# A change to a kernel

A Trainium2 kernel in raw Bass. Each change is traced through the code before it is run; then its result is given, and at the end why.

## The inputs

From the reference program:

~~~python
kernel_name = 'mk_xattn_seq_d4_seqx_r8_858b66'
~~~

The reference program's inputs, by name, type and shape:

~~~text
x: float32 [1, 1024, 128]
ctx_1024: float32 [1, 6404, 128]
mask_1x1xSxS_bk0: bool [1, 1, 1024, 1024]
L0_xattn_attn_norm_w: float32 [128]
L0_xattn_to_qkv_w: float32 [128, 3072]
L0_xattn_to_out_w: float32 [1024, 128]
L0_xattn_persist_mem: float32 [16, 16, 64]
L0_xattn_mem_pool_norm_w: float32 [128]
L0_xattn_to_mem_tokens_w: float32 [128, 128]
L0_xattn_ff_norm_w: float32 [128]
L0_xattn_ff_w1: float32 [128, 682]
L0_xattn_ff_b1: float32 [682]
L0_xattn_ff_w2: float32 [341, 128]
L0_xattn_ff_b2: float32 [128]
L1_xattn_Wq: float32 [128, 128]
L1_xattn_bq: float32 [128]
L1_xattn_Wk: float32 [128, 128]
L1_xattn_bk: float32 [128]
L1_xattn_Wv: float32 [128, 128]
L1_xattn_bv: float32 [128]
L1_xattn_Wo: float32 [128, 128]
L1_xattn_bo: float32 [128]
L1_xattn_W1: float32 [128, 512]
L1_xattn_b1: float32 [512]
L1_xattn_W2: float32 [512, 128]
L1_xattn_b2: float32 [128]
L2_xattn_Wq: float32 [128, 128]
L2_xattn_Wk: float32 [128, 128]
L2_xattn_Wv: float32 [128, 128]
L2_xattn_Wo: float32 [128, 128]
L2_xattn_bo: float32 [128]
L2_xattn_ln_gamma: float32 [128]
L2_xattn_ln_beta: float32 [128]
L3_xattn_sa_wq: float32 [128, 128]
L3_xattn_sa_bq: float32 [128]
L3_xattn_sa_wk: float32 [128, 128]
L3_xattn_sa_bk: float32 [128]
L3_xattn_sa_wv: float32 [128, 128]
L3_xattn_sa_bv: float32 [128]
L3_xattn_sa_wo: float32 [128, 128]
L3_xattn_sa_bo: float32 [128]
L3_xattn_ca_wq: float32 [128, 128]
L3_xattn_ca_bq: float32 [128]
L3_xattn_ca_wk: float32 [128, 128]
L3_xattn_ca_bk: float32 [128]
L3_xattn_ca_wv: float32 [128, 128]
L3_xattn_ca_bv: float32 [128]
L3_xattn_ca_wo: float32 [128, 128]
L3_xattn_ca_bo: float32 [128]
L3_xattn_ff_w1: float32 [128, 512]
L3_xattn_ff_b1: float32 [512]
L3_xattn_ff_w2: float32 [512, 128]
L3_xattn_ff_b2: float32 [128]
L3_xattn_ln1_g: float32 [128]
L3_xattn_ln1_b: float32 [128]
L3_xattn_ln2_g: float32 [128]
L3_xattn_ln2_b: float32 [128]
L3_xattn_ln3_g: float32 [128]
L3_xattn_ln3_b: float32 [128]
~~~

## The kernel

This version passes the check below. Parts that the changes do not touch are left out, as marked.

~~~python
from contextlib import ExitStack
import numpy as np
import concourse.bass as bass
from concourse import mybir
F32 = mybir.dt.float32
BF16 = mybir.dt.bfloat16
U8 = mybir.dt.uint8
ACT = mybir.ActivationFunctionType
ALU = mybir.AluOpType
AX = mybir.AxisListType
P = 128
N = 1024
C = 128
H = 16
HD = C // H
M = 6404
TPI = 4
NPART = 3
NTILE = -(-M // P)
LAST_KEYS = M - (NTILE - 1) * P
CHUNK = 512
NCHUNK = -(-M // CHUNK)
K_RUNS = (3, 2, 1)
NTERM = sum(K_RUNS)
RUN_ROW = [1 + HD * sum(K_RUNS[:p]) for p in range(NPART)]
NR = 1 + NTERM * HD
VC = 3 * HD + 1
QT = N // P
HALF = 512
KRING = 3
KEY_DMAS = 16 * NPART
WV = HD + 1
# ... lines 33 to 44 stand in the diff
SCALE = 1.0 / np.sqrt(np.float32(HD))
DH = 64
SEG = 64
NEX = 32
WK = NEX + P
DFF = 341
FFT = [(0, 128), (128, 128), (256, 85)]
FF = 512
RMS_EPS = 1.1920929e-07
LN_EPS = 1e-05
# ... lines 55 to 63 left out
class Core:
    def __init__(self, nc, ctx):
        self.nc = nc
        self.ctx = ctx
        self.count = 0
# ... lines 69 to 75 left out
    def name(self, text):
        self.count += 1
        return f"{text}_{self.count}"
def scope_tools(k, ctx):
    nc = k.nc
    def sb(text, shape, dt=F32):
        return ctx.enter_context(nc.sbuf_tensor(k.name(text), shape, dt))
    def ps(text, shape):
        return ctx.enter_context(nc.psum_tensor(k.name(text), shape, F32))
    def sem(text):
        k.phase_sems.append(ctx.enter_context(nc.semaphore(k.name(text))))
        return k.phase_sems[-1]
# ... lines 88 to 98 left out
def linear(k, pieces, evacuate, on="vector", beside=None, beside_vector=None):
    nc = k.nc
    with ExitStack() as ctx:
        sb, ps, sem = scope_tools(k, ctx)
# ... lines 103 to 108 left out
        def _(pe):
            for n, (rows, cols, pairs) in enumerate(pieces):
                if n >= 4:
                    pe.wait_ge(bank_free, base + n - 3)
                for i, (w, a) in enumerate(pairs):
                    mm = pe.matmul(banks[n % 4][0:rows, 0:cols], w, a, start=(i == 0), stop=(i == len(pairs) - 1))
                mm.then_inc(product_ready, 1)
        def take(eng):
            for n, (rows, cols, _) in enumerate(pieces):
                eng.wait_ge(product_ready, base + n + 1)
                evacuate(eng, n, banks[n % 4][0:rows, 0:cols]).then_inc(bank_free, 1)
# ... lines 120 to 138 left out
        _, _, sem = scope_tools(k, ctx)
# ... lines 140 to 160 left out
def rms_norm(k, x, w, out, squares, root, n=N):
    nc = k.nc
    width = min(n, HALF)
    parts = range(n // width)
    with ExitStack() as ctx:
        _, ps, sem = scope_tools(k, ctx)
        bank = [ps("mean", [P, HALF]) for _ in parts]
# ... lines 168 to 179 left out
        def _(act):
            for c in parts:
                act.activation(cols(squares, c, width), cols(x, c, width), ACT.Square).then_inc(squared, 1)
# ... lines 183 to 187 left out
        def _(dve):
            for c in parts:
                dve.wait_ge(root_ready, c + 1)
                dve.reciprocal(cols(root, c, width), cols(root, c, width)).then_inc(inverted, 1)
# ... lines 192 to 194 left out
def layer_norm(k, x, g, b, out, centred, root, beside=None):
    nc = k.nc
    with ExitStack() as ctx:
        sb, ps, sem = scope_tools(k, ctx)
        bank = [ps("mean", [P, HALF]) for _ in range(2)]
# ... lines 200 to 214 left out
        def _(pe):
            for c in range(2):
                pe.matmul(bank[c][:], k.mean_w[:], cols(x, c), start=True, stop=True).then_inc(mean_ready, 1)
# ... lines 218 to 233 left out
        def _(dve):
            for c in range(2):
                dve.wait_ge(mean_ready, c + 1)
                dve.tensor_tensor(cols(centred, c), cols(x, c), bank[c][:], ALU.subtract).then_inc(centred_ready, 1)
# ... lines 238 to 243 left out
def load_everything(k, d):
    nc = k.nc
    sb, _, _ = scope_tools(k, k.ctx)
# ... lines 247 to 252 left out
    k.ident_b = sb("ident_b", [P, P], BF16)
# ... lines 254 to 257 left out
    with ExitStack() as ctx:
        _, _, sem = scope_tools(k, ctx)
# ... lines 260 to 269 left out
        def _(dve):
# ... lines 271 to 274 left out
            dve.tensor_copy(k.ident_b[:], k.ident[:]).then_inc(constant, 1)
# ... lines 276 to 293 left out
    sb, _, _ = scope_tools(k, k.ctx)
# ... lines 295 to 298 left out
        sb, _, _ = scope_tools(k, lctx)
# ... lines 300 to 310 left out
        sb, _, _ = scope_tools(k, lctx)
# ... lines 312 to 355 left out
        sb, ps, sem = scope_tools(k, ctx)
# ... lines 357 to 391 left out
def windowed_attention(k, qp, kp, v_tok, v_ext, mask):
    nc = k.nc
    with ExitStack() as ctx:
        sb, ps, sem = scope_tools(k, ctx)
# ... lines 396 to 400 left out
        pr = sb("probs", [P, QT, WK])
        pn = sb("probs_normed", [P, 2, QT, WK])
        nmax = sb("neg_max", [P, 2, QT])
# ... lines 404 to 407 left out
        scores_ready = sem("scores_ready")
        masked_ready = sem("masked_ready")
        max_ready = sem("max_ready")
        exp_ready = sem("exp_ready")
# ... lines 412 to 419 left out
        def _(pe):
            def scores(h):
# ... lines 422 to 424 left out
                for t in range(QT):
                    q = qp[r, h // 2, P * t:P * (t + 1)]
                    mm = pe.matmul(score[:, t, 0:WK], q, kp[r, h // 2, t, :], start=True, stop=True)
                mm.then_inc(scores_ready, 1)
            def turn(h, c):
# ... lines 430 to 433 left out
                for t in range(4):
                    pe.transpose(pt_tok[:, P * t:P * (t + 1)], pn[:, h % 2, 4 * c + t, NEX:WK], k.ident[:])
                    mm = pe.transpose(pt_ext[0:NEX, P * t:P * (t + 1)], pn[:, h % 2, 4 * c + t, 0:NEX], k.ident[:])
                mm.then_inc(turned, 1)
            def values(h, c):
                rows = slice(DH * (h % 2), DH * (h % 2 + 1))
# ... lines 440 to 514 left out
        sb, _, _ = scope_tools(k, lctx)
# ... lines 516 to 543 left out
        sb, ps, sem = scope_tools(k, ctx)
        bank = [ps("q_product", [P, HALF]) for _ in range(2)]
# ... lines 546 to 590 left out
def key_value_terms(k, src, tk, ni, wk, bk, wv, bv_row, k_parts, vb, qb, q_parts,
# ... lines 592 to 594 left out
    with ExitStack() as ctx:
        sb, ps, sem = scope_tools(k, ctx)
# ... lines 597 to 647 left out
        def _(pe):
            for c in range(ni):
# ... lines 650 to 654 left out
                for t in range(TPI):
                    o = cw * c + tk * t
                    mm = pe.matmul(vps[c % 2][0:tk, C * t:C * (t + 1)], src[:, o:o + tk], wv, start=True, stop=True)
# ... lines 658 to 725 left out
def clear_self_rows(k, kb, qb):
    with ExitStack() as ctx:
        _, _, sem = scope_tools(k, ctx)
        cleared = sem("cleared")
# ... lines 730 to 735 left out
def self_attention(k, tk, ni, kb, qb, vb, k_parts, o_raw, mask):
# ... lines 737 to 739 left out
    with ExitStack() as ctx:
        sb, ps, sem = scope_tools(k, ctx)
        sc_bank = [ps("scores", [P, HALF]) for _ in range(2)]
        mx_bank = [ps("max_scores", [P, 2, HALF]) for _ in range(2)]
        acc = ps("values_sum", [P, HALF])
        small = ps("small", [P, HALF])
        pr = sb("probs", [P, 2 * TPI, HALF])
        pr_low = sb("probs_low", [P, 2 * TPI, HALF], BF16)
        mx = sb("chunk_max", [P, 2 * ni * QT])
        nmax = sb("neg_max", [P, QT], BF16)
        keys_loaded = sem("keys_loaded")
        scores_ready = sem("scores_ready")
        exp_ready = sem("exp_ready")
        low_pool = sem("low_pool")
        low_dve = sem("low_dve")
        tile_used = sem("tile_used")
        max_scores = sem("max_scores")
        max_taken = sem("max_taken")
        head_max = sem("head_max")
# ... lines 759 to 784 left out
        def _(sp):
            def load(h, at):
                for p, run_length in enumerate(K_RUNS):
                    rows = RUN_ROW[p]
                    sp.dma_start(kb[rows:rows + HD * run_length, bass.ds(at, nk)],
                                 k_parts[bass.ds(h, 1), 0:run_length].rearrange("o p d n -> (o p d) n"))\
                      .then_inc(keys_loaded, 16)
            for h in range(KRING):
                load(h, h * nk)
                sp.wait_ge(keys_loaded, KEY_DMAS * (h + 1))
            with sp.Fori(KRING, H) as h:
                at = sp.snap((h % KRING) * nk)
                scored = sp.snap((h - KRING + 1) * (2 * TPI * ni))
                sp.wait_ge(scores_ready, scored)
                load(h, at)
            sp.wait_ge(keys_loaded, KEY_DMAS * H)
        @block.tensor
        def _(pe):
            def max_chunk(h, i, n0, units):
                kof = pe.snap((h % KRING) * nk + i * cw)
                qof = pe.snap(h * N)
                for u in units:
                    n = n0 + u
                    if not (isinstance(n, int) and n < 2):
                        pe.wait_ge(max_taken, n - 1)
                    for v in range(2):
                        t = 2 * u + v
                        out = mx_bank[u % 2][:, v, 0:cw]
                        mm = pe.matmul(out, qb[:, bass.ds(qof + t * P, P)], kb[:, bass.ds(kof, cw)],
                                       start=True, stop=False)
                        mm = pe.matmul(out, k.ident_b[:], mask[0][:, bass.ds(i * cw + t * nk, cw)],
                                       start=False, stop=True)
                    mm.then_inc(max_scores, 1)
            def values(tile, slot, first_tile=False, last_tile=False):
# ... lines 819 to 822 left out
                for t in range(QT):
                    half = 2 * slot + t // 4
# ... lines 825 to 828 left out
                    mm = pe.matmul(out, pr_low[0:tk, half, a:a + P], v, start=False, stop=last_tile,
                                   skip_group_check=True)
                mm.then_inc(tile_used, 1)
            def turn_max(h, part):
                pe.wait_ge(head_max, h + 1)
                if not (isinstance(h, int) and h == 0 and part == 0):
                    pe.wait_ge(max_in_q, 2 * h + part)
                for t in range(4):
                    mm = pe.matmul(small[0:1, P * t:P * (t + 1)], nmax[:, 4 * part + t:4 * part + t + 1], k.ident_b[:],
                                   start=True, stop=True)
                mm.then_inc(max_turned, 1)
            def body(h, i, first, last, ahead):
# ... lines 841 to 845 left out
                for j in range(TPI):
                    for c in range(2):
                        n = 2 * TPI * g + 2 * j + c
                        if not (isinstance(n, int) and n < 2):
                            pe.wait_ge(exp_ready, n - 1)
                        mm = pe.matmul(sc_bank[c][0:tk, :], kb[:, bass.ds(kof + j * tk, tk)],
                                       qb[:, bass.ds(qof + c * HALF, HALF)], start=True, stop=False)
                        mm = pe.matmul(sc_bank[c][0:tk, :], k.ident_b[:],
                                       mask[1][:, bass.ds((i * TPI + j) * N + c * HALF, HALF)],
                                       start=False, stop=True)
                        mm.then_inc(scores_ready, 1)
                    if ahead and not (last and ends(h)):
                        if last:
                            if j == 0:
                                pe.wait_ge(keys_loaded, KEY_DMAS * (h + 3))
# ... lines 861 to 871 left out
            pe.wait_ge(keys_loaded, KEY_DMAS)
# ... lines 873 to 875 left out
            pe.wait_ge(keys_loaded, KEY_DMAS * 2)
# ... lines 877 to 883 left out
        def _(act):
# ... lines 885 to 888 left out
            def body(h, i, first, last, ahead):
                g = h * ni + i
                g = g if isinstance(g, int) else act.snap(g)
                for j in range(TPI):
                    tile = TPI * g + j
                    for c in range(2):
                        act.wait_ge(scores_ready, 2 * TPI * g + 2 * j + c + 1)
                        if c == 0 and not (isinstance(tile, int) and tile < TPI):
                            act.wait_ge(tile_used, tile - TPI + 1)
                        act.activation(pr[0:tk, 2 * j + c, :], sc_bank[c][0:tk, :], ACT.Exp).then_inc(exp_ready, 1)
# ... lines 899 to 904 left out
        def _(pool):
            def body(h, i, first, last, ahead):
# ... lines 907 to 909 left out
                for j in range(TPI):
                    pool.wait_ge(exp_ready, 2 * TPI * g + 2 * j + 1)
# ... lines 912 to 915 left out
        def _(dve):
            def take_max(n, slot, i, u):
                dve.wait_ge(max_scores, n + 1)
                dve.tensor_reduce(mx[:, bass.ds(slot * (ni * QT) + i * QT + 2 * u, 2)], mx_bank[u % 2][:, :, 0:cw],
                                  AX.X, ALU.max).then_inc(max_taken, 1)
            def head_maximum(h, taken):
                dve.wait_ge(max_taken, taken)
                if not (isinstance(h, int) and h == 0):
                    dve.wait_ge(max_turned, 2 * h)
                slot = h % 2 if isinstance(h, int) else dve.snap(h % 2)
                dve.tensor_reduce(nmax[:], mx[:, bass.ds(slot * (ni * QT), ni * QT)].rearrange("p (i t) -> p t i", t=QT),
                                  AX.X, ALU.max, negate=True).then_inc(head_max, 1)
            def take_acc(h):
                dve.wait_ge(tile_used, (h + 1) * (TPI * ni))
                copy = dve.tensor_copy(o_raw[:, bass.ds(h * (QT * VC), QT * VC)], acc[:, 0:QT * VC])
                copy.then_inc(acc_taken, 1)
            def low_part(tiles_before, slot, of_last_head=False):
                dve.wait_ge(exp_ready, 2 * tiles_before + 2)
                if of_last_head:
                    half, a = 2 * slot, HALF // 2
                    dve.tensor_tensor(pr_low[0:tk, half, a:HALF], pr[0:tk, half, a:HALF], high(half, a, HALF),
                                      ALU.subtract)
                half = 2 * slot + 1
                dve.tensor_tensor(pr_low[0:tk, half, 0:HALF], pr[0:tk, half, 0:HALF], high(half, 0, HALF),
                                  ALU.subtract).then_inc(low_dve, 1)
            def body(h, i, first, last, ahead):
# ... lines 942 to 945 left out
                for j in range(TPI):
# ... lines 947 to 950 left out
                    if ahead and not (last and ends(h)):
                        hm, im = (h + 2, 0) if last else (h + 1, i + 1)
                        slot = hm % 2 if isinstance(hm, int) else dve.snap(hm % 2)
# ... lines 954 to 963 left out
def normalised_output(k, o_raw, out_t, any_key):
    nc = k.nc
    with ExitStack() as lctx:
        sb, _, _ = scope_tools(k, lctx)
# ... lines 968 to 972 left out
        seen = any_key[:].unsqueeze(1).to_broadcast([P, H, QT])
# ... lines 974 to 981 left out
        with ExitStack() as ctx:
            _, ps, sem = scope_tools(k, ctx)
            bank = [ps("turned", [P, HALF]) for _ in range(2)]
            turned = sem("turned")
            copied = sem("copied")
# ... lines 987 to 993 left out
            def _(act):
                for c in range(2):
                    act.wait_ge(turned, 4 * (c + 1))
                    act.activation(cols(out_t, c), bank[c][:], ACT.Copy).then_inc(copied, 1)
def head_rows(half):
    return slice(64 * half, 64 * half + KROWS)
def score_rows(half):
    return slice(64 * half, 64 * half + KROWS + 1)
def key_terms(k, wk, bk, kb, qb, q_parts, k_parts):
    nc = k.nc
    with ExitStack() as ctx:
        sb, ps, sem = scope_tools(k, ctx)
        bank = [ps("k_product", [P, CHUNK]) for _ in range(3)]
# ... lines 1007 to 1017 left out
        def width(c):
            return min(CHUNK, M - CHUNK * c)
        @block.gpsimd
        def _(pool):
            for half in range(2):
                pool.memset(kb[64 * half + 32:64 * half + 64, :].bitcast(F32), PAIR_OF_ONES).then_inc(ones, 1)
            pool.wait_ge(ones, 2)
        @block.tensor
        def _(pe):
            for c in range(NCHUNK):
                if c >= 3:
                    pe.wait_ge(rest_ready, c - 2)
                pe.matmul(bank[c % 3][:, 0:width(c)], wk, k.ctx_t[:, CHUNK * c:CHUNK * c + width(c)],
                          start=True, stop=True).then_inc(product, 1)
        @block.scalar
        def _(act):
            def middle_part(c):
                act.wait_ge(rest_ready, c + 1)
                act.activation(part[:, 1, c % 3, 0:width(c)], rest[:, c % 3, 0:width(c)], ACT.Copy).then_inc(middle, 1)
            for c in range(NCHUNK):
                act.wait_ge(product, c + 1)
                if c >= 3:
                    act.wait_ge(stored[c % 3], 16 * NPART * (c // 3))
                src = bank[c % 3][:, 0:width(c)]
                if bk is None:
                    act.activation(part[:, 0, c % 3, 0:width(c)], src, ACT.Copy).then_inc(high, 1)
                else:
                    act.activation(part[:, 0, c % 3, 0:width(c)], src, ACT.Identity, bias=bk).then_inc(high, 1)
                if c >= 1:
                    middle_part(c - 1)
            middle_part(NCHUNK - 1)
        @block.vector
        def _(dve):
            def low_part(c):
                dve.wait_ge(middle, c + 1)
                dve.tensor_tensor(part[:, 2, c % 3, 0:width(c)], rest[:, c % 3, 0:width(c)],
                                  part[:, 1, c % 3, 0:width(c)], ALU.subtract).then_inc(low, 1)
            for c in range(NCHUNK):
# ... lines 1056 to 1058 left out
                src, first = bank[c % 3][:, 0:width(c)], part[:, 0, c % 3, 0:width(c)]
                if bk is None:
                    dve.tensor_tensor(rest[:, c % 3, 0:width(c)], src, first, ALU.subtract).then_inc(rest_ready, 1)
                else:
                    dve.scalar_tensor_tensor(out=rest[:, c % 3, 0:width(c)], in0=src, scalar=bk, in1=first,
# ... lines 1064 to 1066 left out
            low_part(NCHUNK - 1)
        @block.sync
        def _(sp):
            for half in range(2):
                for p in range(NPART):
                    for r in range(K_RUNS[p]):
                        row = 64 * half + FIRST_ROW[p] + HD * r
                        sp.dma_start(qb[row:row + HD, 0:H * HALF].rearrange("r (h n) -> r h n", h=H),
                                     q_parts[:, p, :, HALF * half:HALF * (half + 1)].rearrange("h d n -> d h n"))\
                          .then_inc(fetched, 16)
            for c in range(NCHUNK):
                sp.wait_ge(high, c + 1)
                sp.wait_ge(middle, c + 1)
                sp.wait_ge(low, c + 1)
                for p in range(NPART):
                    sp.dma_start(k_parts[:, p, :, CHUNK * c:CHUNK * c + width(c)], part[:, p, c % 3, 0:width(c)])\
                      .then_inc(stored[c % 3], 16)
# ... lines 1084 to 1111 stand in the diff
        sb, ps, sem = scope_tools(k, ctx)
        sc = ps("scores", [P, 3, HALF])
        mxb = ps("max_scores", [P, 2, 2, CHUNK])
        acc = ps("values_sum", [P, HALF])
# ... lines 1116 to 1121 stand in the diff
        v_ones = sem("v_ones")
        keys_loaded = [sem("keys_loaded") for _ in range(KRING)]
# ... lines 1124 to 1138 stand in the diff
        @block.sync
        def _(sp):
            def load_keys(h):
                for half in range(2):
                    for p, run_length in enumerate(K_RUNS):
                        row = 64 * half + FIRST_ROW[p]
                        sp.dma_start(keys(slice(row, row + HD * run_length), h, 0, M),
# ... lines 1146 to 1159 stand in the diff
            load_keys(0)
            load_keys(1)
            max_rows(0)
# ... lines 1163 to 1169 stand in the diff
                if h + 1 < H:
                    max_rows(h + 1)
            store_values(H - 1)
            for b in range(2):
# ... lines 1174 to 1191 stand in the diff
                if c < NCHUNK - 1:
                    for t in range(4):
                        o = CHUNK * c + P * t
                        mm = pe.matmul(sc[:, c % 3, P * t:P * (t + 1)], k.ctx_t[:, o:o + P], wv, start=True, stop=True)
                else:
                    o = CHUNK * c
                    for t in range(2):
                        pe.matmul(sc[:, c % 3, P * t:P * (t + 1)], k.ctx_t[:, o + P * t:o + P * (t + 1)], wv,
                                  start=True, stop=True)
                    for half in range(2):
# ... lines 1202 to 1254 stand in the diff
                values(i)
        @block.scalar
        def _(act):
            def place(dst_rows, t0, count, src):
                return act.activation(vb[dst_rows, :, t0:t0 + count, 0:HD].rearrange("p h t d -> p t h d"),
                                      src.rearrange("p (t h d) -> p t h d", t=count, h=H), ACT.Copy)
            for c in range(NCHUNK - 1):
                act.wait_ge(v_product, c + 1)
                place(slice(0, P), 4 * c, 4, sc[:, c % 3, :]).then_inc(v_copied, 1)
            c = NCHUNK - 1
            act.wait_ge(v_product, NCHUNK)
            place(slice(0, P), 4 * c, 2, sc[:, c % 3, 0:2 * P])
# ... lines 1267 to 1296 stand in the diff
                dve.wait_ge(tile_used, NTILE * (h + 1))
                if h >= 2:
# ... lines 1299 to 1314 stand in the diff
        sb, _, sem = scope_tools(k, ctx)
        sums = sb("sums", [P, N])
        totals = sb("totals", [P, N])
        fetched = [sem("fetched") for _ in range(4)]
        inverted = sem("inverted")
        scaled = sem("scaled")
        block = open_phase(k, ctx)
        @block.sync
        def _(sp):
            for b in range(4):
                sp.dma_start(cols(totals, b, QBLOCK),
                             o_whole[:, 32 * b + HD:32 * b + WV, :].to_broadcast([H, HD, QBLOCK])).then_inc(fetched[b], 16)
                sp.dma_start(cols(sums, b, QBLOCK), o_whole[:, 32 * b:32 * b + HD, :]).then_inc(fetched[b], 16)
        @block.vector
        def _(dve):
# ... lines 1330 to 1332 left out
            for b in range(4):
# ... lines 1334 to 1336 left out
                if bv is not None:
# ... lines 1338 to 1340 left out
    sb, _, _ = scope_tools(k, ctx)
# ... lines 1342 to 1348 left out
        sb, _, _ = scope_tools(k, lctx)
# ... lines 1350 to 1356 left out
        linear(k, [(P, HALF, [(w2[:, g, :], hid[:, g, HALF * c:HALF * (c + 1)]) for g in range(FF // P)])
                   for c in range(2)],
               lambda e, n, b: e.scalar_tensor_tensor(out=cols(k.x, n), in0=b, scalar=b2, in1=cols(k.x, n),
                                                      op0=ALU.add, op1=ALU.add))
def project_residual(k, o_t, w, b):
    linear(k, halves(P, w, o_t), lambda e, n, bank: e.scalar_tensor_tensor(
        out=cols(k.x, n), in0=bank, scalar=b, in1=cols(k.x, n), op0=ALU.add, op1=ALU.add))
def program(nc, d, out):
    with ExitStack() as ctx:
        k = Core(nc, ctx)
# ... lines 1367 to 1373 stand in the diff
        sb, _, _ = scope_tools(k, ctx)
        kb = k.key_ring
        qb = k.queries
        hn = sb("normed", [P, N])
        o_t = hn
        def attend(prefix, src, w, bq, bk, bv, then=lambda: None):
            with ExitStack() as c2:
# ... lines 1381 to 1387 stand in the diff
        with ExitStack() as c2:
            weights = []
            attend("L1_xattn_", k.x, ("Wq", "Wk", "Wv"), v["L1_xattn_bq"], v["L1_xattn_bk"], v["L1_xattn_bv"],
                   then=lambda: weights.append(load_ffn(k, c2, "ff1", d["ff_w1_1"], d["ff_b1_1"], d["ff_w2_1"])))
            project_residual(k, o_t, k.w["L1_xattn_Wo"], v["L1_xattn_bo"])
            ffn(k, k.x, weights[0], v["L1_xattn_b2"], gelu=True)
        attend("L2_xattn_", k.x, ("Wq", "Wk", "Wv"), None, None, None)
        project_residual(k, o_t, k.w["L2_xattn_Wo"], v["L2_xattn_bo"])
        with ExitStack() as c2:
# ... lines 1397 to 1416 left out
            vb = s2("values", [P, H, QT, VC], BF16)
            o_raw = s2("o_raw", [P, H * QT * VC])
            clear_self_rows(k, kb, qb)
            query_terms(k, hn, k.w["L3_xattn_sa_wq"], v["L3_xattn_sa_bq"], q_parts)
            key_value_terms(k, hn, P, 2, k.w["L3_xattn_sa_wk"], v["L3_xattn_sa_bk"], k.w["L3_xattn_sa_wv"],
                            d["bv_sa"], k_self, vb, qb, q_parts,
                            beside_vector=lambda dve: dve.tensor_reduce(any_key[:], bytes_qk[:], AX.X, ALU.max))
            self_attention(k, P, 2, kb, qb, vb, k_self, o_raw, (m_qk, m_kq))
# ... lines 1425 to 1430 left out
        with ExitStack() as c2:
            weights = []
            attend("L3_xattn_", hn, ("ca_wq", "ca_wk", "ca_wv"), v["L3_xattn_ca_bq"], v["L3_xattn_ca_bk"], v["L3_xattn_ca_bv"],
                   then=lambda: weights.append(load_ffn(k, c2, "ff3", d["ff_w1_3"], d["ff_b1_3"], d["ff_w2_3"])))
# ... lines 1435 to 1501 left out
~~~

## The check

Each version is built for the chip and then run in the instruction-level simulator with its race detector on. The run must end, and the outputs must be finite and agree with the reference within bounds. A version can fail by a data race, a semaphore race, a deadlock, NaN or inf, wrong values, a read of memory that it has not written, or a refusal by the build. The simulator fills memory that was never written with NaN and refuses most reads of bytes that still belong to an earlier tile.

## Change 1, to the kernel above

~~~diff
--- before.py
+++ after.py
@@ -33,12 +33,22 @@
 KROWS = NTERM * HD
 FIRST_ROW = [HD * sum(K_RUNS[:p]) for p in range(NPART)]
 HEAD_SLOTS = 2 * (NTILE - 1) + 1
-HEAD_UNITS = 4 * NCHUNK
-NOPS = 2 * (H * HEAD_SLOTS // 3) + (1 if H * HEAD_SLOTS % 3 else 0)
+HELP_CHUNKS = 8
+HELPS = 2 * HELP_CHUNKS
+HELP_AT = [4, 11, 18, 25, 32]
+EXP_TRIPLES = -(-HEAD_SLOTS // 3)
+TRIPLES = EXP_TRIPLES + len(HELP_AT)
+FIRST_OPS = 2 * len(HELP_AT) + 2
+NOPS = 2 * TRIPLES * (H - 1) - 1 + 2 * EXP_TRIPLES - 1
+HEAD_UNITS = 4 * NCHUNK - HELP_CHUNKS
+TURN_AFTER = 2
+NENTRY = H * (HEAD_UNITS + 1)
 RING = 15
 HOLD = 6
-LEAD = 12
+LEAD = 6
 QBLOCK = 256
+HELP_FOLDS = HELP_CHUNKS - 1 + 2
+HEAD_MAX_AT = 34
 LAG = 2
 BIG = 1.0e30
 PAIR_OF_ONES = float(np.uint32(0x3F803F80).view(np.float32))
@@ -1084,28 +1094,71 @@
             for b in range(3):
                 sp.wait_ge(stored[b], 16 * NPART * len(range(b, NCHUNK, 3)))
             sp.wait_ge(fetched, 16 * 2 * NTERM)
-def slots_through(op):
-    return 3 * ((op + 1) // 2) + (2 if op % 2 == 0 else 0)
-def op_of_slot(g):
-    return 2 * (g // 3) + (1 if g % 3 == 2 else 0)
-def slots_of_op(op):
-    return range(slots_through(op) - (2 if op % 2 == 0 else 1), slots_through(op))
-def tiles_in(slots):
-    return NTILE * (slots // HEAD_SLOTS) + (slots % HEAD_SLOTS) // 2
-def units_through(op):
-    return min(H * HEAD_UNITS, HEAD_UNITS + LEAD + -(-HEAD_UNITS * slots_through(op - op % 2) // HEAD_SLOTS))
+def op_number(h, triple, odd):
+    return 2 * TRIPLES * h + 2 * triple + odd - (1 if h == H - 1 else 0)
+def op_place(n):
+    h = min(n // (2 * TRIPLES), H - 1)
+    if n >= op_number(H - 1, 0, 0):
+        h = H - 1
+    at = n - op_number(h, 0, 0)
+    return h, at // 2, at % 2
+def triple_of_exp(h, e):
+    if h == H - 1:
+        return e
+    return e + sum(1 for at in HELP_AT if at <= e + HELP_AT.index(at))
+def exps_before(h, triple):
+    if h == H - 1:
+        return triple
+    return triple - sum(1 for at in HELP_AT if at < triple)
+def op_of_slot(h, x):
+    return op_number(h, triple_of_exp(h, x // 3), 1 if x % 3 == 2 else 0)
+def exp_slots(h, triple, odd):
+    if h < H - 1 and triple in HELP_AT:
+        return range(0)
+    x = 3 * exps_before(h, triple)
+    return range(x + 2, min(x + 3, HEAD_SLOTS)) if odd else range(x, x + 2)
+def helps_of(h, triple, odd):
+    if h < H - 1 and triple in HELP_AT:
+        i = 1 + 3 * HELP_AT.index(triple)
+        return h + 1, (range(i + 2, i + 3) if odd else range(i, i + 2))
+    if h < H - 2 and triple == TRIPLES - 1 and odd:
+        return h + 2, range(0, 1)
+    return None
+def first_help(p):
+    if p == 0:
+        return 0, range(0, 1)
+    if p == FIRST_OPS - 1:
+        return 1, range(0, 1)
+    i = 1 + 3 * ((p - 1) // 2)
+    return 0, (range(i, i + 2) if p % 2 == 1 else range(i + 2, i + 3))
+def entries_through(n):
+    last = NENTRY if n > op_number(H - 2, HEAD_MAX_AT, 1) else NENTRY - 1
+    return min(last, HEAD_UNITS + LEAD + -(-(HEAD_UNITS + 1) * (n + 1) // (2 * TRIPLES)))
+def max_entry(w):
+    if w < HEAD_UNITS:
+        return 0, w
+    h, v = (w - HEAD_UNITS) // (HEAD_UNITS + 1) + 1, (w - HEAD_UNITS) % (HEAD_UNITS + 1)
+    if h == H or v == TURN_AFTER:
+        return h - 1, None
+    return h, (v if v < TURN_AFTER else v - 1)
+def unit_of(v):
+    tiles = QT // 2 - 1
+    if v < tiles * HELP_CHUNKS:
+        return v // tiles, 1 + v % tiles
+    v -= tiles * HELP_CHUNKS
+    return HELP_CHUNKS + v // 4, v % 4
 def tiles_through():
     done, total = [], 0
-    for op in range(NOPS):
-        if op % 2 == 1 and op >= 3:
-            slots = slots_through(op - 2)
-            ready = tiles_in(slots)
-            if slots % HEAD_SLOTS < HOLD:
-                ready = min(ready, NTILE * (slots // HEAD_SLOTS))
+    for n in range(NOPS):
+        if n >= 3 and op_place(n)[2] == 1:
+            h, triple, odd = op_place(n - 2)
+            slots = exp_slots(h, triple, odd)
+            x = slots[-1] + 1 if slots else 3 * exps_before(h, triple)
+            ready = NTILE * h + (NTILE if x >= HEAD_SLOTS else x // 2 if x >= HOLD else 0)
             total = max(total, min(ready, total + 2))
         done.append(total)
     return done
-def cross_attention(k, kb, qb, vb, k_parts, nm, o_whole, wv):
+def cross_attention(k, kb, qb, vb, k_parts, o_whole, wv):
     nc = k.nc
     tiles_by = tiles_through()
     with ExitStack() as ctx:
@@ -1116,6 +1169,8 @@
         pr = sb("probs", [P, RING, HALF])
         mx = sb("chunk_max", [P, 2, NCHUNK, 2, QT // 2])
         nmax = sb("neg_max", [P, QT], BF16)
+        nrow = sb("neg_max_rows", [QT, P], BF16)
+        hb = sb("helped_scores", [P, HELPS, CHUNK], BF16)
         acc_s = sb("values_sum_s", [P, 2, QBLOCK])
         v_product = sem("v_product")
         v_copied = sem("v_copied")
@@ -1124,15 +1179,24 @@
         max_scores = sem("max_scores")
         max_taken = sem("max_taken")
         head_max = sem("head_max")
-        max_stored = sem("max_stored")
         rows_loaded = sem("rows_loaded")
         scores_ready = sem("scores_ready")
-        exp_ready = sem("exp_ready")
+        act_done = sem("act_done")
+        folded = sem("folded")
+        helped = sem("helped")
+        cleared = sem("cleared")
         tile_used = sem("tile_used")
         acc_zeroed = sem("acc_zeroed")
         acc_taken = sem("acc_taken")
         o_stored = [sem("o_stored") for _ in range(2)]
         block = open_phase(k, ctx)
+        def helps_copied(h, i):
+            if h == 0:
+                return 1 + (0 if i == 0 else 2 * ((i - 1) // 3) + (2 if i % 3 == 0 else 1))
+            triple, odd = HELP_AT[(i - 1) // 3], (1 if i % 3 == 0 else 0)
+            return FIRST_OPS + op_number(h - 1, triple, odd) + 1
+        def turn_entry(h):
+            return NENTRY - 1 if h == H - 1 else HEAD_UNITS + h * (HEAD_UNITS + 1) + TURN_AFTER
         def keys(half, h, lo, hi):
             at = (h % KRING) * M
             return kb[half, at + lo:at + hi]
@@ -1146,14 +1210,11 @@
                                      k_parts[h, 0:run_length].rearrange("p d n -> (p d) n"))\
                           .then_inc(keys_loaded[h % KRING], 16)
             def max_rows(h):
-                sp.wait_ge(head_max, h + 1)
-                sp.dma_start(nm[h].rearrange("t p -> p t"), nmax[:],
-                             allow_slow_non_contiguous=True).then_inc(max_stored, 16)
-                sp.wait_ge(max_stored, 16 * (h + 1))
+                sp.wait_ge(max_taken, turn_entry(h) + 1)
                 for half in range(2):
                     row = 64 * half + KROWS
                     sp.dma_start(qb[row:row + 1, HALF * h:HALF * (h + 1)].rearrange("o (j p) -> o j p", p=P),
-                                 nm[h:h + 1, 4 * half:4 * (half + 1)]).then_inc(rows_loaded, 16)
+                                 nrow[4 * half:4 * (half + 1), :]).then_inc(rows_loaded, 16)
             def store_values(h):
                 sp.wait_ge(acc_taken, h + 1)
                 sp.dma_start(o_whole[h], acc_s[:, h % 2, :]).then_inc(o_stored[h % 2], 16)
@@ -1163,7 +1224,7 @@
             for h in range(H):
                 if h + 2 < H:
                     if h >= 1:
-                        sp.wait_ge(scores_ready, op_of_slot(HEAD_SLOTS * h - 1) + 1)
+                        sp.wait_ge(scores_ready, FIRST_OPS + op_of_slot(h - 1, HEAD_SLOTS - 1) + 1)
                     load_keys(h + 2)
                 if h >= 1:
                     store_values(h - 1)
@@ -1174,18 +1235,35 @@
                 sp.wait_ge(o_stored[b], 16 * (H // 2))
         @block.tensor
         def _(pe):
-            def max_unit(u):
-                h, c, j = u // HEAD_UNITS, u % HEAD_UNITS // 4, u % 4
+            seen = []
+            def need_keys(h):
+                if h not in seen:
+                    seen.append(h)
+                    pe.wait_ge(keys_loaded[h % KRING], 16 * 2 * NPART * (h // KRING + 1))
+            def max_matmul(out, h, c, j, half):
                 w = min(CHUNK, M - CHUNK * c)
-                if u % HEAD_UNITS == 0:
-                    pe.wait_ge(keys_loaded[h % KRING], 16 * 2 * NPART * (h // KRING + 1))
-                if u >= 2:
-                    pe.wait_ge(max_taken, u - 1)
-                for half in range(2):
-                    rows = head_rows(half)
-                    mm = pe.matmul(mxb[:, u % 2, half, 0:w], qb[rows, HALF * h + P * j:HALF * h + P * (j + 1)],
-                                   keys(rows, h, CHUNK * c, CHUNK * c + w), start=True, stop=True)
-                mm.then_inc(max_scores, 1)
+                rows = head_rows(half)
+                return pe.matmul(out[:, 0:w], qb[rows, HALF * h + P * j:HALF * h + P * (j + 1)],
+                                 keys(rows, h, CHUNK * c, CHUNK * c + w), start=True, stop=True)
+            def max_entries(lo, hi):
+                for w in range(lo, hi):
+                    h, v = max_entry(w)
+                    if w >= 2:
+                        pe.wait_ge(max_taken, w - 1)
+                    if v is None:
+                        pe.wait_ge(head_max, h + 1)
+                        mm = pe.matmul(mxb[0:QT, w % 2, 0, 0:P], nmax[:], k.ident_b[:], start=True, stop=True)
+                    else:
+                        need_keys(h)
+                        c, j = unit_of(v)
+                        for half in range(2):
+                            mm = max_matmul(mxb[:, w % 2, half, :], h, c, j, half)
+                    mm.then_inc(max_scores, 1)
+            def help_op(at, h, halves_of_units):
+                need_keys(h)
+                for b, i in enumerate(halves_of_units):
+                    mm = max_matmul(sc[:, at + b, :], h, i // 2, 0, i % 2)
+                mm.then_inc(scores_ready, 1)
             def value_projection(c):
                 if c >= 3:
                     pe.wait_ge(v_copied, c - 2)
@@ -1202,53 +1280,61 @@
                         mm = pe.matmul(sc[32 * half:32 * half + LAST_KEYS, c % 3, 2 * P:3 * P], k.ctx_t[:, M - LAST_KEYS:M],
                                        wv, start=True, stop=True)
                 mm.then_inc(v_product, 1)
-            def score_slot(g):
-                h, x = g // HEAD_SLOTS, g % HEAD_SLOTS
+            def score_slot(h, x, bank):
                 q = slice(HALF * h, HALF * (h + 1))
                 if x < 2 * (NTILE - 1):
                     rows, t = score_rows(x % 2), x // 2
-                    return pe.matmul(sc[:, g % 3, :], keys(rows, h, P * t, P * (t + 1)), qb[rows, q],
+                    return pe.matmul(sc[:, bank, :], keys(rows, h, P * t, P * (t + 1)), qb[rows, q],
                                      start=True, stop=True)
                 for half in range(2):
                     rows = score_rows(half)
-                    mm = pe.matmul(sc[32 * half:32 * half + LAST_KEYS, g % 3, :], keys(rows, h, M - LAST_KEYS, M),
+                    mm = pe.matmul(sc[32 * half:32 * half + LAST_KEYS, bank, :], keys(rows, h, M - LAST_KEYS, M),
                                    qb[rows, q], start=True, stop=True)
                 return mm
-            def score_op(n):
-                if n >= 2:
-                    pe.wait_ge(exp_ready, n - 1)
-                for g in slots_of_op(n):
-                    if g % HEAD_SLOTS == 0:
-                        pe.wait_ge(rows_loaded, 32 * (g // HEAD_SLOTS + 1))
-                    mm = score_slot(g)
+            def ring_op(n):
+                h, triple, odd = op_place(n)
+                pe.wait_ge(act_done, FIRST_OPS + n - 1)
+                help_job = helps_of(h, triple, odd)
+                if help_job is not None:
+                    help_op(2 * odd, *help_job)
+                    return
+                for b, x in enumerate(exp_slots(h, triple, odd)):
+                    if x == 0:
+                        pe.wait_ge(rows_loaded, 32 * (h + 1))
+                    mm = score_slot(h, x, 2 * odd + b)
                 mm.then_inc(scores_ready, 1)
             def values(i):
                 h, t = i // NTILE, i % NTILE
                 tail = t == NTILE - 1
-                g = HEAD_SLOTS * h + 2 * t
-                pe.wait_ge(exp_ready, op_of_slot(g if tail else g + 1) + 1)
+                x = 2 * t
+                pe.wait_ge(act_done, FIRST_OPS + op_of_slot(h, x if tail else x + 1) + 1)
                 if t == 0 and h >= 1:
                     pe.wait_ge(acc_taken, h)
                 for b in range(4):
                     rows = slice(32 * (b // 2), 32 * (b // 2) + LAST_KEYS) if tail else slice(0, P)
-                    slot = (g if tail else g + b // 2) % RING
+                    slot = (3 * EXP_TRIPLES * h + (x if tail else x + b // 2)) % RING
                     mm = pe.matmul(acc[32 * b:32 * b + WV, 0:QBLOCK], vb[rows, h, t, :],
                                    pr[rows, slot, QBLOCK * (b % 2):QBLOCK * (b % 2 + 1)],
                                    start=(t == 0), stop=tail, skip_group_check=True)
                 mm.then_inc(tile_used, 1)
             pe.wait_ge(acc_zeroed, 1)
-            for c in range(3):
-                value_projection(c)
-            for u in range(HEAD_UNITS + LEAD):
-                max_unit(u)
-                if u % 4 == 3 and u // 4 + 3 < NCHUNK:
-                    value_projection(u // 4 + 3)
-            pe.wait_ge(v_copied, NCHUNK + 1)
+            for w in range(HEAD_UNITS + LEAD):
+                max_entries(w, w + 1)
+                if w < 2 * NCHUNK:
+                    if w % 2 == 1:
+                        value_projection(w // 2)
+                    continue
+                p = w - 2 * NCHUNK
+                if p == 0:
+                    pe.wait_ge(v_copied, NCHUNK + 1)
+                if p < FIRST_OPS:
+                    if p >= 2:
+                        pe.wait_ge(act_done, p if p == FIRST_OPS - 1 else p - 1)
+                    help_op(0 if p % 2 == 1 and p < FIRST_OPS - 1 else 2, *first_help(p))
             pe.wait_ge(v_ones, 1)
             for n in range(NOPS):
-                score_op(n)
-                for u in range(units_through(n - 1) if n else HEAD_UNITS + LEAD, units_through(n)):
-                    max_unit(u)
+                ring_op(n)
+                max_entries(entries_through(n - 1) if n else HEAD_UNITS + LEAD, entries_through(n))
                 for i in range(tiles_by[n - 1] if n else 0, tiles_by[n]):
                     values(i)
             for i in range(tiles_by[NOPS - 1], H * NTILE):
@@ -1267,30 +1353,66 @@
             for half in range(2):
                 rows = slice(32 * half, 32 * half + LAST_KEYS)
                 place(rows, NTILE - 1, 1, sc[rows, c % 3, 2 * P:3 * P]).then_inc(v_copied, 1)
+            def copy_help(at, h, halves_of_units):
+                a, b = halves_of_units[0], halves_of_units[-1] + 1
+                if a == 0 and h >= 1:
+                    act.wait_ge(folded, h)
+                act.activation(hb[:, a:b, :], sc[:, at:at + b - a, :], ACT.Copy).then_inc(act_done, 1)
+            for p in range(FIRST_OPS):
+                act.wait_ge(scores_ready, p + 1)
+                copy_help(0 if p % 2 == 1 and p < FIRST_OPS - 1 else 2, *first_help(p))
             for n in range(NOPS):
-                slots = slots_of_op(n)
-                act.wait_ge(scores_ready, n + 1)
-                if slots[-1] >= RING:
-                    freed = slots[-1] - RING
-                    act.wait_ge(tile_used, NTILE * (freed // HEAD_SLOTS) + freed % HEAD_SLOTS // 2 + 1)
-                a, b = slots[0], slots[-1] + 1
-                act.activation(pr[:, a % RING:a % RING + b - a, :], sc[:, a % 3:a % 3 + b - a, :], ACT.Exp)\
-                   .then_inc(exp_ready, 1)
+                h, triple, odd = op_place(n)
+                act.wait_ge(scores_ready, FIRST_OPS + n + 1)
+                help_job = helps_of(h, triple, odd)
+                if help_job is not None:
+                    copy_help(2 * odd, *help_job)
+                    continue
+                slots = exp_slots(h, triple, odd)
+                g, count = 3 * EXP_TRIPLES * h + slots[0], len(slots)
+                freed = g + count - 1 - RING
+                if freed >= 0:
+                    act.wait_ge(tile_used, NTILE * (freed // (3 * EXP_TRIPLES))
+                                + min(freed % (3 * EXP_TRIPLES) // 2, NTILE - 1) + 1)
+                act.activation(pr[:, g % RING:g % RING + count, :], sc[:, 2 * odd:2 * odd + count, :], ACT.Exp)\
+                   .then_inc(act_done, 1)
         @block.gpsimd
         def _(pool):
             pool.memset(vb[:, :, :, HD:WV], 1.0).then_inc(v_ones, 1)
         @block.vector
         def _(dve):
-            def take_max(u):
-                h, c, j = u // HEAD_UNITS, u % HEAD_UNITS // 4, u % 4
-                w = min(CHUNK, M - CHUNK * c)
-                dve.wait_ge(max_scores, u + 1)
-                dve.tensor_reduce(mx[:, h % 2, c, :, j], mxb[:, u % 2, :, 0:w], AX.X, ALU.max)\
-                   .then_inc(max_taken, 1)
-            def head_maximum(h):
-                dve.wait_ge(max_taken, HEAD_UNITS * (h + 1))
-                if h >= 1:
-                    dve.wait_ge(max_stored, 16 * h)
+            def take_entry(w):
+                h, v = max_entry(w)
+                dve.wait_ge(max_scores, w + 1)
+                if v is None:
+                    if h >= 1:
+                        dve.wait_ge(rows_loaded, 32 * h)
+                    dve.tensor_copy(nrow[:], mxb[0:QT, w % 2, 0, 0:P]).then_inc(max_taken, 1)
+                else:
+                    c, j = unit_of(v)
+                    width = min(CHUNK, M - CHUNK * c)
+                    dve.tensor_reduce(mx[:, h % 2, c, :, j], mxb[:, w % 2, :, 0:width], AX.X, ALU.max)\
+                       .then_inc(max_taken, 1)
+            def fold(h, t):
+                first, last = 3 * t + 1, 3 * t + 4
+                done = HELP_FOLDS * h
+                for unit in range(max(1, first // 2), last // 2):
+                    copied = helps_copied(h, 2 * unit + 1)
+                    dve.wait_ge(act_done, copied)
+                    if unit > 1:
+                        dve.wait_ge(helped, done + unit - 1)
+                    dve.tensor_tensor(hb[:, 0:2, :], hb[:, 0:2, :], hb[:, 2 * unit:2 * unit + 2, :], ALU.max)\
+                       .then_inc(helped, 1)
+                if t == len(HELP_AT) - 1:
+                    for s, width in enumerate((CHUNK // 2, CHUNK // 4)):
+                        dve.wait_ge(helped, done + HELP_CHUNKS - 1 + s)
+                        dve.tensor_tensor(hb[:, 0:2, 0:width], hb[:, 0:2, 0:width], hb[:, 0:2, width:2 * width], ALU.max)\
+                           .then_inc(helped, 1)
+                    dve.wait_ge(helped, done + HELP_FOLDS)
+                    dve.tensor_reduce(mx[:, h % 2, 0, :, 0], hb[:, 0:2, 0:CHUNK // 4], AX.X, ALU.max).then_inc(folded, 1)
+            def head_maximum(h, entries):
+                dve.wait_ge(max_taken, entries)
+                dve.wait_ge(folded, h + 1)
                 dve.tensor_reduce(nmax[:], mx[:, h % 2].rearrange("p c g j -> p (g j) c"), AX.X, ALU.max, negate=True)\
                    .then_inc(head_max, 1)
             def take_values(h):
@@ -1299,16 +1421,31 @@
                     dve.wait_ge(o_stored[h % 2], 16 * (h // 2))
                 dve.tensor_copy(acc_s[:, h % 2, :], acc[:, 0:QBLOCK]).then_inc(acc_taken, 1)
             dve.memset(acc[:], 0.0).then_inc(acc_zeroed, 1)
-            dve.wait_ge(acc_zeroed, 1)
-            u = 0
-            for h in range(H):
-                last = next((n for n in range(NOPS) if tiles_by[n] >= NTILE * (h + 1)), NOPS - 1)
-                while u < units_through(last):
-                    take_max(u)
-                    u += 1
-                    if u % HEAD_UNITS == 0:
-                        head_maximum(u // HEAD_UNITS - 1)
-                take_values(h)
+            dve.memset(mx[:], -3.0e38).then_inc(cleared, 1)
+            dve.wait_ge(cleared, 1)
+            for w in range(HEAD_UNITS + LEAD):
+                take_entry(w)
+                t = (w - 2 * NCHUNK - 4) // 2
+                if w % 2 == 0 and 0 <= t < len(HELP_AT):
+                    fold(0, t)
+                if w == HEAD_UNITS - 1:
+                    head_maximum(0, w + 1)
+            units_done = 1
+            for n in range(NOPS):
+                for w in range(entries_through(n - 1) if n else HEAD_UNITS + LEAD, entries_through(n)):
+                    take_entry(w)
+                    if max_entry(w)[1] == HEAD_UNITS - 1:
+                        ready, units_done = w + 1, units_done + 1
+                h, triple, odd = op_place(n)
+                if h < H - 1 and odd and triple - 2 in HELP_AT:
+                    t = HELP_AT.index(triple - 2)
+                    fold(h + 1, t)
+                if h < H - 1 and odd and triple == HEAD_MAX_AT:
+                    assert units_done == h + 2
+                    head_maximum(h + 1, ready)
+                if n and tiles_by[n] // NTILE > tiles_by[n - 1] // NTILE:
+                    take_values(tiles_by[n - 1] // NTILE)
+            take_values(H - 1)
 def cross_output(k, o_whole, bv, out_t):
     nc = k.nc
     with ExitStack() as ctx:
@@ -1367,7 +1504,6 @@
         q_parts = nc.dram_tensor("q_parts", [H, NPART, HD, N], BF16).ap()
         k_parts = nc.dram_tensor("k_parts", [H, NPART, HD, M], BF16).ap()
         k_self = nc.dram_tensor("k_self", [H, NPART, HD, N], BF16).ap()
-        nm = nc.dram_tensor("neg_max_rows", [H, QT, P], BF16).ap()
         o_whole = nc.dram_tensor("o_whole", [H, P, QBLOCK], F32).ap()
         load_everything(k, d)
         windowed_layer(k, d)
@@ -1381,7 +1517,7 @@
                 vb = scope_tools(k, c2)[0]("values", [P, H, NTILE, WV])
                 query_terms(k, src, k.w[prefix + w[0]], bq, q_parts)
                 key_terms(k, k.w[prefix + w[1]], bk, kb, qb, q_parts, k_parts)
-                cross_attention(k, kb, qb, vb, k_parts, nm, o_whole, k.w[prefix + w[2]])
+                cross_attention(k, kb, qb, vb, k_parts, o_whole, k.w[prefix + w[2]])
             then()
             cross_output(k, o_whole, bv, o_t)
         v = k.v
~~~

### Trace

1. The hunks, in order.
   - Constants: NTILE = 51, NCHUNK = 13, HEAD_SLOTS = 101, EXP_TRIPLES = 34, TRIPLES = 39, FIRST_OPS = 12, HEAD_UNITS = 44, NENTRY = 720, NOPS = 1170 - 1 + 67 = 1236.
   - Schedule functions: slots are counted per head; "help" ops put 16 score halves (chunks 0-7, j = 0) through `sc`.
   - `cross_attention` buffers: `nm` goes; `nrow` and `hb` come. Semaphores `act_done`, `folded`, `helped`, `cleared` come; `max_stored` and `exp_ready` go.
   - SP: `max_rows` reads `nrow` directly.
   - PE: `max_entries`, `help_op`, `ring_op`; `sc` banks are now `2 * odd + b`.
   - ACT: `copy_help` beside the exps.
   - DVE: `take_entry`, `fold`, a memset of `mx`, a new loop.
   - `program`: `nm` and its argument are dropped.

2. Entry numbering. `max_entry(w)` gives head 0 for w < 44, then 45 entries a head, with v = 2 the transposing matmul. w = 719 gives h = 16, so (15, None). `turn_entry(0)` = 46, `turn_entry(1)` = 91, `turn_entry(15)` = 719. `unit_of` covers 3 * 8 + 4 * 5 = 44 units. The counts agree.

3. Are all of `mx` and `hb` written before reading? Chunks 1-7 at j = 0 have no unit of their own; `dve.memset(mx[:], -3.0e38)` fills them and the DVE waits on `cleared`. `hb` slots 0-15 are filled by `range(0,1)`, then pairs and singles. `fold(0, 0)` takes unit 1 and waits `helps_copied(0, 3)` = 3, which covers slots 0-3. Later t take units 2; 3, 4; 5; 6, 7. That is seven increments plus two narrowings, so HELP_FOLDS = 9 matches. Closed.

4. Can `hb` be overwritten while it is folded? Slot 0 of head h waits `act.wait_ge(folded, h)`, and later copies follow it on ACT's strict FIFO queue. The final reduce carries `folded`. Closed.

5. Is `nmax` or `nrow` rewritten too early? `head_maximum(h)` follows the DVE's `take_entry` of the earlier turn, whose `max_scores` wait shows that the PE has finished reading `nmax`. `nrow` is guarded by `rows_loaded >= 32 * h`. Closed.

6. Does the turn entry deadlock? For h = 1 the DVE computes the maximum at n = 69, after entries through 50 + ceil(45 * 70 / 78) = 91, that is w ≤ 90. The PE issues w = 91 at a later n. For the last head, n = 1161 has limit 719, and n = 1162 reaches 720, so w = 719 is issued there, after the DVE's work for n = 1161. No cycle.

7. `max_rows` shape: the destination is [1, 4, 128] and the source [4, 128], the same 512 elements. The kept load of `cols(totals, b, QBLOCK)` from a [H, HD, QBLOCK] source also has unequal ranks, so the builder accepts such a pair. The source partitions come from dim 0 of `nrow`.

8. PSUM total: `sc` 3 banks, `mxb` 4, `acc` 1, which makes 8. `hb` adds 16 * 512 * 2 = 16384 bytes a partition; the SBUF total cannot be formed from the printed lines.

9. Banks of `sc` in the opening ops. p = 0 is in bank 2, p = 1 in 0-1, and so on to p = 10 in bank 2. p = 11 is also in bank 2, so two neighbours share a bank. The code answers this: `pe.wait_ge(act_done, p if p == FIRST_OPS - 1 else p - 1)` waits for 11, which includes p = 10. `ring_op(0)` waits 11 and uses banks 0-1, last used by p = 9. `ring_op(1)` waits 12, which includes p = 11. Closed.

10. Banks in the ring. `ring_op(n)` waits `FIRST_OPS + n - 1`, which guarantees ACT is done with ring op n - 2 and says nothing of n - 1. This is enough only while even and odd ops alternate. At a middle head boundary: op 1091 is (13, 38, odd), a help for head 15 in bank 2, and op 1092 is (14, 0, even) in banks 0-1. This alternates.

11. Does it also alternate from head 14 to 15? `op_number(15, 0, 0)` = 1170 - 1 = 1169. `op_place(1168)`: 1168 // 78 = 14, remainder 76, so (14, 38, even). There `exps_before(14, 38)` = 33, and `exp_slots` gives range(99, 101), in banks 0 and 1. `op_place(1169)` is (15, 0, even): slots 0 and 1, in banks 0 and 1. The odd op between them has been dropped. Two consecutive even ops share both banks.

12. What the PE waits for before op 1169: `act_done >= 12 + 1169 - 1` = 1180. ACT reaches 1180 after the 12 first ops and ring ops 0..1167. The exp of op 1168, reading `sc[:, 0:2, :]`, is increment 1181. Thus nothing in this wait covers it.

13. Might another wait cover it?
    - `rows_loaded >= 512` at x == 0 depends on entry 719, issued at n = 1162, and on `folded` 16 and `head_max` 16. The fold waits `helps_copied(15, 15)` = 12 + 1157 + 1 = 1170, below 1181. The SP's `store_values(13)` depends on head 13's values.
    - `max_entries` after op 1168 is empty, since 720 was reached at n = 1162.
    - `values`: `tiles_through` advances only at odd ops, and n = 1168 is even. At n = 1167 it looks at op 1165, whose slot 95 ends tile 47, so its waits ask for at most op 1165.
    
    None orders the exp of op 1168 before the matmuls of op 1169.

14. How it plays out. ACT begins op 1168 after op 1167 in FIFO order, and the end of op 1167 is the very event that lifts 1180. If the rows are already loaded, the PE then writes banks 0-1 while ACT reads them. The Trainium skill says two engines on one PSUM bank and quadrant at once collide, and that software has to guard by bank. Even where timing happened to separate them, no semaphore orders the two accesses, so the detector has an unordered write after read.

15. Remaining places. The `pr` ring uses g = 102h + x; 102 is divisible by 3, so pairs never wrap, and the `tile_used` index `min(freed % 102 // 2, 50)` is right, slot 101 included. `need_keys` guards each new key use, and `scores_ready` of head h - 1's last op precedes the reload of its ring slot.

16. Forecast: the deciding fault is at the boundary from head 14 to head 15, where op 1169's matmuls overwrite `sc` banks 0-1 with no order after the exp of op 1168. It does not depend on the inputs, and no earlier fault was found. A data race on PSUM is the expected report; wrong probabilities would only follow from it.

Verdict before the run: it fails with a data race (chance of passing: 7 in 100).

### Result

The version failed with a data race.

~~~text
PsumBankConflict: PSUM bank conflict (core 0): PE WRITE(scores_165) and the earlier PE WRITE(scores_165) both use PSUM bank 0, partitions 0-31, and nothing orders them: the earlier instruction is PE instruction #6997 and engine PE is only synchronized with PE instructions through #6988. PSUM collision: two Tensor Engine matmuls from different row tiles (stationary operands at SBUF partitions 64 and 0, tiling mode 64x128) write the same PSUM bank quadrant (partitions 0-127 and 0-127) without ordering. The PE array runs different row tiles of one tiling mode concurrently; on trn2 this is NRT error 1004 (PSUM_COLLISION) at 4 or more fp32 columns per matmul and silently wrong sums at 1-2 columns.
Prior Instruction I-11794 :  PE Matmult wait:S[act_done_185]>=1179 out=[dt.float32@scores_165_set:[[1536, 128], [1, 512]]] in=[dt.bfloat16@queries_9_set+1055744:[[16384, 49], [1, 512]], dt.bfloat16@key_ring_104_set+1248648:[[19212, 49], [1, 128]]] start_tensor_calc=True stop_tensor_calc=True tile_size=(64, 128) tile_position=(64, 0) 
Current Instruction I-11799 :  PE Matmult wait:S[rows_loaded_183]>=512 out=[dt.float32@scores_165_set:[[1536, 128], [1, 512]]] in=[dt.bfloat16@queries_9_set+7680:[[16384, 49], [1, 512]], dt.bfloat16@key_ring_104_set:[[19212, 49], [1, 128]]] start_tensor_calc=True stop_tensor_calc=True tile_size=(64, 128) tile_position=(0, 0) 
~~~

## Trying a fix

Steps 11 and 12 found it. The earlier matmul, with wait 1179, is slot 99 of op 1168 in bank 0 on row tile 64; the current one, with rows_loaded 512, is slot 0 of op 1169 there on row tile 0. Op 1169 must wait for `act_done` 1181.

~~~diff
--- before.py
+++ after.py
@@ -1294,5 +1294,5 @@
             def ring_op(n):
                 h, triple, odd = op_place(n)
-                pe.wait_ge(act_done, FIRST_OPS + n - 1)
+                pe.wait_ge(act_done, FIRST_OPS + n - (0 if n == op_number(H - 1, 0, 0) else 1))
                 help_job = helps_of(h, triple, odd)
                 if help_job is not None:
~~~

The wait of 1181 covers the exp of op 1168, which itself follows that op's matmuls. The new risk is a deadlock: this exp needs `tile_used` 757, but values through about 762 are issued by n = 1167, and op 1170 already waited for 1181. Elsewhere even and odd ops alternate. No buffer grows; head 15 and the later layers have not been seen to run. Chance of passing: 90 in 100.

The patched version passed the check.

The run confirms that asking for 1181 at op 1169 removes the reported conflict, that no deadlock follows, and that head 15 and the later layers pass in the simulator; the patched version was not run on a chip. The patch cures the fault with one stronger wait. It gives up only issuing op 1169 during the exp of op 1168, which the shared banks forbid anyway. The code shows no other such boundary.

## Why change 1 failed

The rule comes from the message and the Trainium skill's PSUM page: different row tiles must not access one bank together, and software must order them. Before the change, even and odd ops always alternated between banks 0-1 and bank 2, so a wait reaching back two ops was enough. By that page a chip would be exposed to error 1004 or wrong data when the accesses overlap; not run.

The trace in hindsight. Steps 11 to 13 decided it, and their numbers hold when recounted. Steps 14 and 16 put the conflict between PE's new writes and ACT's read; the message names two matmuls instead, a pair the trace did not mention, left open by the same missing wait. Step 7 inferred from a kept load that the builder accepts the `nrow` transfer, and the first run bears this out, since the kernel built. The SBUF total left open in step 8 is settled for the build in the same way. The trace named no second fault, and the patched version showed none.

To carry over. When a schedule drops or merges an op, check at that boundary that a wait reaching back a fixed number of ops still covers the last user of the same PSUM banks, both the reading engine and earlier matmuls from another row tile.
